# Masked cross-attention with residual, layer norms and quantised LoRA feed-forward

A Trainium2 kernel in raw Bass, and a series of changes to it. Each change is traced through the code, then its result is given.

Setup loads the weights, quantises the feed-forward kernel, adds its LoRA product and broadcasts the bias; `setup_done` then opens a loop over eight batches on each compute engine. The printed shapes give ST = 4, KT = 8, HT = 8 and H = 16, so a batch has NI = 46 projection items and NU = 64 attention units (one head of one 128-row tile). For each unit the tensor engine writes scores into one half of `gp_s`, the vector engine adds the mask and takes the row maximum into `g_s` and `g_max`, the scalar engine applies `Exp`, and the tensor engine transposes and multiplies by `g_v`. After every 16 units a tail runs the output projection, residual, layer norm and feed-forward through `gp_w` into one half of `g_y`, which the sync engine stores. All order between engines comes from counting semaphores, several of which the tensor and scalar engines raise once before the loop.

## The inputs

The reference program's inputs, by name, type and shape:

~~~text
x: float32 [8, 512, 256]
ctx_1024: float32 [8, 1024, 256]
mask_1x1xSxS2_bk1: bool [1, 1, 512, 1024]
L0_xattn_w_q: float32 [256, 1024]
L0_xattn_w_k: float32 [256, 1024]
L0_xattn_w_v: float32 [256, 1024]
L0_xattn_w_o: float32 [1024, 256]
L0_ffn_kernel: float32 [256, 256]
L0_ffn_bias: float32 [256]
L0_ffn_a: float32 [256, 16]
L0_ffn_b: float32 [16, 256]
~~~

## The kernel

This version passes the check below.

~~~python
import concourse.bass as bass
from concourse import mybir
from contextlib import ExitStack
fp32 = mybir.dt.float32
fp16 = mybir.dt.float16
bf16 = mybir.dt.bfloat16
i32 = mybir.dt.int32
u8 = mybir.dt.uint8
ALU = mybir.AluOpType
ACT = mybir.ActivationFunctionType
AX = mybir.AxisListType
P = 128
EPS = 1e-5
QMAX = 7.0
ROUND = 1.5 * 2.0 ** 23
LOWEST = -3.0e38
MASKED = -1.0e30
def xattn_ffn(nc, x, ctx_in, mask, w_q, w_k, w_v, w_o, kern, bias, lora_a, lora_b, out):
    B, S, D = x.shape
    K = ctx_in.shape[1]
    HD = w_q.shape[1]
    DH = 64
    H = HD // DH
    R = lora_a.shape[1]
    ST, KT, DT, HT = S // P, K // P, D // P, HD // P
    SCALE = DH ** -0.5
    x_v = x.rearrange("b (t p) d -> b p t d", p=P)
    out_v = out.rearrange("b (t p) d -> b t p d", p=P)
    ctx_v = ctx_in.rearrange("b (t p) d -> b p t d", p=P)
    mask_v = mask.rearrange("a c (t p) k -> p (a c t) k", p=P)
    es = ExitStack()
    with es:
        def sb(name, shape, dt=fp32):
            return es.enter_context(nc.sbuf_tensor(name, shape, dt))
        def sem(name):
            return es.enter_context(nc.semaphore(name))
        ident = sb("ident", [P, P])
        ones_row = sb("ones_row", [1, P])
        neg_half = sb("neg_half", [P, ST])
        wq = sb("wq", [P, DT, HD])
        wk = sb("wk", [P, DT, HD])
        wv = sb("wv", [P, DT, HD])
        wo = sb("wo", [P, HT, D])
        ffn_w = sb("ffn_w", [P, DT, D])
        ffn_t = sb("ffn_t", [P, DT, D])
        ffn_scale = sb("ffn_scale", [P, 4])
        a_sb = sb("a_sb", [P, DT, R])
        aT = sb("aT", [R, D])
        b_sb = sb("b_sb", [R, D])
        bias_row = sb("bias_row", [1, D])
        bias_all = sb("bias_all", [P, D])
        mask_u8 = sb("mask_u8", [P, ST, K], u8)
        g_mask = sb("g_mask", [P, ST, K])
        g_x = sb("g_x", [P, ST, D])
        g_c = sb("g_c", [P, KT, D])
        g_xn = sb("g_xn", [P, ST, D])
        g_xT = sb("g_xT", [P, DT, S])
        g_cT = sb("g_cT", [P, DT, K])
        g_qT = sb("g_qT", [P, HT, S])
        g_kT = sb("g_kT", [P, HT, K])
        g_v = sb("g_v", [P, KT, H, DH + 1])
        g_s = sb("g_s", [P, K])
        g_p = sb("g_p", [P, K])
        g_pT = sb("g_pT", [P, KT, P])
        g_o = sb("g_o", [P, HD])
        g_oT = sb("g_oT", [P, HT, P])
        g_max = sb("g_max", [P, 2])
        g_nan = sb("g_nan", [P, ST])
        wait_slot = sb("wait_slot", [P, 1])
        g_inv = sb("g_inv", [P, 1])
        stats = sb("stats", [P, ST, 6])
        mean_var = sb("mean_var", [P, ST, 2])
        var_eps = sb("var_eps", [P, ST])
        rstd = sb("rstd", [P, ST])
        g_x1 = sb("g_x1", [P, D])
        g_x1b = sb("g_x1b", [P, D])
        g_x2 = sb("g_x2", [P, D])
        g_x2T = sb("g_x2T", [P, DT, P])
        g_y = sb("g_y", [P, 2, D])
        gp_s = es.enter_context(nc.psum_tensor("gp_s", [P, 2, K], fp32))
        gp_t = [es.enter_context(nc.psum_tensor(f"gp_t{i}", [P, 512], fp32)) for i in range(2)]
        gp_o = es.enter_context(nc.psum_tensor("gp_o", [P, 512], fp32))
        gp_w = es.enter_context(nc.psum_tensor("gp_w", [P, 512], fp32))
        ident_made = sem("ident_made")
        consts_made = sem("consts_made")
        w_loaded = sem("w_loaded")
        ffn_loaded = sem("ffn_loaded")
        mask_loaded = sem("mask_loaded")
        setup_dve = sem("setup_dve")
        ffn_max_part = sem("ffn_max_part")
        ffn_max_all = sem("ffn_max_all")
        aT_made = sem("aT_made")
        aT_copied = sem("aT_copied")
        lora_made = sem("lora_made")
        bias_made = sem("bias_made")
        setup_done = sem("setup_done")
        gx_loaded = sem("gx_loaded")
        gc_loaded = sem("gc_loaded")
        g_dve = sem("g_dve")
        g_var = sem("g_var")
        g_rstd = sem("g_rstd")
        g_xn_made = sem("g_xn_made")
        g_item_made = sem("g_item_made")
        g_item_dve = sem("g_item_dve")
        g_item_act = sem("g_item_act")
        g_scores = sem("g_scores")
        g_masked = sem("g_masked")
        g_probs = sem("g_probs")
        g_probsT = sem("g_probsT")
        g_pT_dve = sem("g_pT_dve")
        g_pT_act = sem("g_pT_act")
        g_pv = sem("g_pv")
        g_inv_made = sem("g_inv_made")
        g_o_made = sem("g_o_made")
        g_tail_made = sem("g_tail_made")
        g_tail_used = sem("g_tail_used")
        g_x1_made = sem("g_x1_made")
        g_x1b_made = sem("g_x1b_made")
        g_x2_made = sem("g_x2_made")
        y_made = sem("y_made")
        y_stored = [sem(f"y_stored{i}") for i in range(2)]
        block = es.enter_context(nc.Block())
        ITEMS = []
        for d in range(DT):
            ITEMS.append(("xT", d, 0))
        for d in range(DT):
            for c in range(K // 512):
                ITEMS.append(("cT", d, c))
        for m in range(HT):
            ITEMS.append(("q", m, 0))
        for m in range(HT):
            for c in range(K // 512):
                ITEMS.append(("k", m, c))
        for t in range(KT):
            for c in range(HD // 512):
                ITEMS.append(("v", t, c))
        NI = len(ITEMS)
        assert NI % 2 == 0
        NU = ST * H
        TAIL = 5
        def item_evacuation(eng, kind, i, j, src, copy, scale_copy):
            if kind == "xT":
                return copy(g_xT[:, i, :], src[:, :])
            if kind == "cT":
                return copy(g_cT[:, i, j * 512:(j + 1) * 512], src[:, :])
            if kind == "q":
                return scale_copy(g_qT[:, i, :], src[:, :])
            if kind == "k":
                return copy(g_kT[:, i, j * 512:(j + 1) * 512], src[:, :])
            n = 512 // DH
            return copy(g_v[:, i, j * n:(j + 1) * n, 0:DH], src[:, :].rearrange("p (h d) -> p h d", h=n))
        @block.sync
        def _(sp):
            sp.dma_start(wq[:, :, :], w_q.rearrange("(t p) n -> p t n", p=P)).then_inc(w_loaded, 16)
            sp.dma_start(wk[:, :, :], w_k.rearrange("(t p) n -> p t n", p=P)).then_inc(w_loaded, 16)
            sp.dma_start(wv[:, :, :], w_v.rearrange("(t p) n -> p t n", p=P)).then_inc(w_loaded, 16)
            sp.dma_start(wo[:, :, :], w_o.rearrange("(t p) n -> p t n", p=P)).then_inc(w_loaded, 16)
            with sp.Fori(0, B) as b:
                sp.wait_ge(y_made, b * ST + 1)
                sp.dma_start(g_x[:, :, :], x_v[b]).then_inc(gx_loaded, 16)
                sp.dma_start(g_c[:, :, :], ctx_v[b]).then_inc(gc_loaded, 16)
                for t in range(ST):
                    sp.wait_ge(y_made, b * ST + (t + 2))
                    sp.dma_start(out_v[b, t], g_y[:, t % 2, :]).then_inc(y_stored[t % 2], 16)
            for i in range(2):
                sp.wait_ge(y_stored[i], 16 * (B * ST // 2 + 1))
        @block.gpsimd
        def _(pool):
            nc.gpsimd.memset(ident[:, :], 0.0).then_inc(ident_made, 1)
            pool.wait_ge(ident_made, 1)
            nc.gpsimd.affine_select(out=ident[:, :], in_=ident[:, :], compare_op=ALU.not_equal, fill=1.0, base=0,
                                    pattern=[[-1, P]], channel_multiplier=1).then_inc(ident_made, 1)
            nc.gpsimd.memset(ones_row[:, :], 1.0).then_inc(consts_made, 1)
            nc.gpsimd.memset(neg_half[:, :], -0.5).then_inc(consts_made, 1)
            nc.gpsimd.memset(g_v[:, :, :, DH:DH + 1], 1.0).then_inc(consts_made, 1)
            pool.wait_ge(ffn_max_part, 1)
            nc.gpsimd.partition_all_reduce(ffn_scale[:, 1:2], ffn_scale[:, 0:1], P,
                                           bass.bass_isa.ReduceOp.max).then_inc(ffn_max_all, 1)
            pool.wait_ge(consts_made, 3)
            pool.wait_ge(setup_done, 1)
            with pool.Fori(0, B) as b:
                pool.wait_ge(g_var, b * (ST + 1) + 1)
                nc.gpsimd.tensor_tensor(rstd[:, :], var_eps[:, :], neg_half[:, :], ALU.pow).then_inc(g_rstd, 1)
                for t in range(ST):
                    pool.wait_ge(g_var, b * (ST + 1) + (t + 2))
                    nc.gpsimd.tensor_tensor(rstd[:, 0:1], var_eps[:, 0:1], neg_half[:, 0:1],
                                            ALU.pow).then_inc(g_rstd, 1)
                    pool.wait_ge(g_x1_made, b * ST + (t + 1))
                    nc.gpsimd.tensor_tensor(g_x1b[:, :], g_x1[:, :], bias_all[:, :], ALU.add).then_inc(g_x1b_made, 1)
        @block.scalar
        def _(act):
            act.dma_start(ffn_w[:, :, :], kern.rearrange("(t p) n -> p t n", p=P)).then_inc(ffn_loaded, 16)
            act.dma_start(a_sb[:, :, :], lora_a.rearrange("(t p) r -> p t r", p=P)).then_inc(ffn_loaded, 16)
            act.dma_start(b_sb[:, :], lora_b).then_inc(ffn_loaded, 16)
            act.dma_start(bias_row[:, :], bias.rearrange("(o n) -> o n", o=1)).then_inc(ffn_loaded, 16)
            act.dma_start(mask_u8[:, :, :], mask_v).then_inc(mask_loaded, 16)
            act.sem_inc(y_stored[0], 16)
            act.sem_inc(y_stored[1], 16)
            act.wait_ge(setup_done, 1)
            with act.Fori(0, B) as b:
                for n in range(1, NI, 2):
                    kind, i, j = ITEMS[n]
                    act.wait_ge(g_item_made, b * NI + (n + 1))
                    item_evacuation(act, kind, i, j, gp_t[1],
                                    lambda o, s: nc.scalar.activation(o, s, ACT.Copy),
                                    lambda o, s: nc.scalar.activation(o, s, ACT.Copy, scale=SCALE)) \
                        .then_inc(g_item_act, 1)
                for u in range(NU):
                    act.wait_ge(g_masked, b * NU + (u + 2))
                    act.wait_ge(g_probsT, b * NU + (u + 1))
                    nc.scalar.activation(g_p[:, :], g_s[:, :], ACT.Exp, bias=g_max[:, 1:2]).then_inc(g_probs, 1)
                    act.wait_ge(g_probsT, b * NU + (u + 2))
                    nc.scalar.activation(g_pT[:, KT // 2:KT, :].rearrange("p t q -> p (t q)"), gp_t[1][:, :],
                                         ACT.Copy).then_inc(g_pT_act, 1)
        @block.vector
        def _(dve):
            chain = [0]
            def link(ins, base=0):
                chain[0] += 1
                ins.then_inc(g_dve, 1)
                dve.wait_ge(g_dve, base + chain[0])
            dve.wait_ge(ffn_loaded, 64)
            nc.vector.tensor_reduce(ffn_scale[:, 0:1], ffn_w[:, :, :].rearrange("p t n -> p (t n)"), AX.X, ALU.max,
                                    apply_absolute_value=True).then_inc(ffn_max_part, 1)
            dve.wait_ge(aT_made, 1)
            nc.vector.tensor_copy(aT[:, :], gp_w[0:R, 0:D]).then_inc(aT_copied, 1)
            dve.wait_ge(ffn_max_all, 1)
            link(nc.vector.tensor_scalar(ffn_scale[:, 2:3], ffn_scale[:, 1:2], 1.0 / QMAX, None, ALU.mult))
            link(nc.vector.reciprocal(ffn_scale[:, 3:4], ffn_scale[:, 2:3]))
            link(nc.vector.tensor_scalar(ffn_t[:, :, :], ffn_w[:, :, :], ffn_scale[:, 3:4], ROUND, ALU.mult, ALU.add))
            link(nc.vector.tensor_scalar(ffn_w[:, :, :], ffn_t[:, :, :], ROUND, QMAX, ALU.subtract, ALU.min))
            link(nc.vector.tensor_scalar(ffn_t[:, :, :], ffn_w[:, :, :], -8.0, ffn_scale[:, 2:3], ALU.max, ALU.mult))
            dve.wait_ge(lora_made, 1)
            nc.vector.tensor_tensor(ffn_w[:, :, :], ffn_t[:, :, :],
                                    gp_o[:, :].rearrange("p (t n) -> p t n", t=DT), ALU.add).then_inc(setup_dve, 1)
            dve.wait_ge(bias_made, 1)
            nc.vector.tensor_copy(bias_all[:, :], gp_w[:, 0:D]).then_inc(setup_dve, 1)
            dve.wait_ge(mask_loaded, 16)
            link(nc.vector.tensor_copy(g_mask[:, :, :], mask_u8[:, :, :]))
            link(nc.vector.tensor_scalar(g_mask[:, :, :], g_mask[:, :, :], MASKED, None, ALU.mult))
            link(nc.vector.tensor_reduce(g_nan[:, :], g_mask[:, :, :], AX.X, ALU.max))
            nc.vector.tensor_scalar(g_nan[:, :], g_nan[:, :], MASKED, 0.0, ALU.mult, ALU.mult).then_inc(setup_dve, 1)
            dve.wait_ge(setup_dve, 3)
            dve.sem_inc(setup_done, 1)
            chain_setup = chain[0]
            LINKS = ST + 1 + NU + ST * 2
            with dve.Fori(0, B) as b:
                chain[0] = 0
                base = b * LINKS + chain_setup
                def link(ins, apart=False):
                    chain[0] += 1
                    ins.then_inc(g_dve, 1)
                    dve.wait_ge(g_dve, base + chain[0])
                    if apart:
                        nc.vector.memset(wait_slot[:, :], 0.0)
                dve.wait_ge(gx_loaded, b * 16 + 16)
                for t in range(ST):
                    ins = nc.vector.bn_stats(stats[:, t, :], g_x[:, t, :])
                    link(ins, t == ST - 1)
                for t in range(ST):
                    ins = nc.vector.bn_aggr(mean_var[:, t, :], stats[:, t, :])
                link(ins)
                nc.vector.tensor_scalar(var_eps[:, :], mean_var[:, :, 1], EPS, None, ALU.add).then_inc(g_var, 1)
                dve.wait_ge(g_rstd, b * (ST + 1) + 1)
                for t in range(ST):
                    nc.vector.tensor_scalar(g_xn[:, t, :], g_x[:, t, :], mean_var[:, t, 0:1], rstd[:, t:t + 1],
                                            ALU.subtract, ALU.mult).then_inc(g_xn_made, 1)
                for n in range(0, NI, 2):
                    kind, i, j = ITEMS[n]
                    dve.wait_ge(g_item_made, b * NI + (n + 1))
                    item_evacuation(dve, kind, i, j, gp_t[0], nc.vector.tensor_copy,
                                    lambda o, s: nc.vector.tensor_scalar(o, s, SCALE, None, ALU.mult)) \
                        .then_inc(g_item_dve, 1)
                def mask_scores(u):
                    t = u // H
                    dve.wait_ge(g_scores, b * NU + (u + 1))
                    dve.wait_ge(g_probs, b * NU + (u + 1))
                    nc.vector.memset(wait_slot[:, :], 0.0)
                    link(nc.vector.tensor_tensor_reduce(
                        out=g_s[:, :], in0=gp_s[:, u % 2, :], in1=g_mask[:, t, :], scale=1.0, scalar=LOWEST,
                        op0=ALU.add, op1=ALU.max, accum_out=g_max[:, 0:1]))
                    nc.vector.tensor_scalar(g_max[:, 1:2], g_max[:, 0:1], -1.0, None, ALU.mult).then_inc(g_masked, 1)
                def norm_heads(u):
                    h = u % H
                    dve.wait_ge(g_pv, b * NU + (u + 1))
                    dve.wait_ge(g_o_made, b * NU + (u + 1))
                    nc.vector.reciprocal(g_inv[:, :], gp_o[:, DH:DH + 1]).then_inc(g_inv_made, 1)
                    dve.wait_ge(g_inv_made, b * NU + (u + 1))
                    nc.vector.tensor_scalar(g_o[:, h * DH:(h + 1) * DH], gp_o[:, 0:DH], g_inv[:, :],
                                            g_nan[:, u // H:u // H + 1], ALU.mult, ALU.add).then_inc(g_o_made, 1)
                mask_scores(0)
                for u in range(NU):
                    dve.wait_ge(g_probsT, b * NU + (u + 2))
                    nc.vector.tensor_copy(g_pT[:, 0:KT // 2, :].rearrange("p t q -> p (t q)"), gp_t[0][:, :]) \
                        .then_inc(g_pT_dve, 1)
                    if u + 1 < NU:
                        mask_scores(u + 1)
                    norm_heads(u)
                    if u % H == H - 1:
                        t = u // H
                        for i in range(2):
                            dve.wait_ge(g_tail_made, b * (ST * TAIL) + (TAIL * t + i + 1))
                            nc.vector.tensor_copy(
                                g_oT[:, i * HT // 2:(i + 1) * HT // 2, :].rearrange("p t q -> p (t q)"),
                                gp_w[:, :]).then_inc(g_tail_used, 1)
                        dve.wait_ge(g_tail_made, b * (ST * TAIL) + (TAIL * t + 3))
                        ins = nc.vector.tensor_tensor(g_x1[:, :], gp_w[:, 0:D], g_x[:, t, :], ALU.add)
                        ins.then_inc(g_x1_made, 1)
                        dve.wait_ge(g_x1_made, b * ST + (t + 1))
                        link(nc.vector.bn_stats(stats[:, 0, :], g_x1[:, :]), True)
                        link(nc.vector.bn_aggr(mean_var[:, 0, :], stats[:, 0, :]))
                        nc.vector.tensor_scalar(var_eps[:, 0:1], mean_var[:, 0, 1:2], EPS, None, ALU.add) \
                            .then_inc(g_var, 1)
                        dve.wait_ge(g_rstd, b * (ST + 1) + (t + 2))
                        nc.vector.tensor_scalar(g_x2[:, :], g_x1[:, :], mean_var[:, 0, 0:1], rstd[:, 0:1],
                                                ALU.subtract, ALU.mult).then_inc(g_x2_made, 1)
                        dve.wait_ge(g_tail_made, b * (ST * TAIL) + (TAIL * t + 4))
                        nc.vector.tensor_copy(g_x2T[:, :, :].rearrange("p t q -> p (t q)"), gp_w[:, 0:D]) \
                            .then_inc(g_tail_used, 1)
                        dve.wait_ge(g_tail_made, b * (ST * TAIL) + (TAIL * t + 5))
                        dve.wait_ge(g_x1b_made, b * ST + (t + 1))
                        dve.wait_ge(y_stored[t % 2], b * (16 * ST // 2) + 16 * (t // 2 + 1))
                        nc.vector.tensor_tensor(g_y[:, t % 2, :], gp_w[:, 0:D], g_x1b[:, :], ALU.add) \
                            .then_inc(y_made, 1)
                assert chain[0] == LINKS, (chain[0], LINKS)
        @block.tensor
        def _(pe):
            pe.wait_ge(ident_made, 2)
            pe.wait_ge(ffn_loaded, 64)
            for d in range(DT):
                mm = nc.tensor.transpose(gp_w[0:R, d * P:(d + 1) * P], a_sb[:, d, :], ident[:, :])
            mm.then_inc(aT_made, 1)
            pe.wait_ge(aT_copied, 1)
            for d in range(DT):
                mm = nc.tensor.matmul(gp_o[:, d * D:(d + 1) * D], aT[:, d * P:(d + 1) * P], b_sb[:, :],
                                      start=True, stop=True)
            mm.then_inc(lora_made, 1)
            pe.wait_ge(consts_made, 3)
            nc.tensor.matmul(gp_w[:, 0:D], ones_row[:, :], bias_row[:, :], start=True, stop=True) \
                .then_inc(bias_made, 1)
            pe.wait_ge(w_loaded, 64)
            pe.wait_ge(setup_done, 1)
            pe.sem_inc(g_item_dve, 1)
            pe.sem_inc(g_item_act, 1)
            pe.sem_inc(g_probs, 1)
            pe.sem_inc(g_masked, 1)
            pe.sem_inc(y_made, 1)
            pe.sem_inc(g_probsT, 1)
            pe.sem_inc(g_o_made, 1)
            with pe.Fori(0, B) as b:
                for n, (kind, i, j) in enumerate(ITEMS):
                    dst = gp_t[n % 2]
                    pe.wait_ge(g_item_dve if n % 2 == 0 else g_item_act, b * (NI // 2) + (n // 2 + 1))
                    if kind == "xT":
                        for t in range(ST):
                            if i == 0:
                                pe.wait_ge(g_xn_made, b * ST + (t + 1))
                            mm = nc.tensor.transpose(dst[:, t * P:(t + 1) * P], g_xn[:, t, i * P:(i + 1) * P],
                                                     ident[:, :])
                    elif kind == "cT":
                        pe.wait_ge(gc_loaded, b * 16 + 16)
                        for t in range(4):
                            mm = nc.tensor.transpose(dst[:, t * P:(t + 1) * P],
                                                     g_c[:, 4 * j + t, i * P:(i + 1) * P], ident[:, :])
                    else:
                        if kind == "q" and i == 0:
                            pe.wait_ge(g_item_dve, b * (NI // 2) + (n // 2 + 1))
                            pe.wait_ge(g_item_act, b * (NI // 2) + (n // 2 + 1))
                        w, mov = {"q": (wq, g_xT), "k": (wk, g_cT), "v": (g_cT, wv)}[kind]
                        for d in range(DT):
                            if kind == "v":
                                mm = nc.tensor.matmul(dst[:, :], g_cT[:, d, i * P:(i + 1) * P],
                                                      wv[:, d, j * 512:(j + 1) * 512],
                                                      start=(d == 0), stop=(d == DT - 1))
                            else:
                                mm = nc.tensor.matmul(dst[:, :], w[:, d, i * P:(i + 1) * P],
                                                      mov[:, d, j * 512:(j + 1) * 512],
                                                      start=(d == 0), stop=(d == DT - 1))
                    mm.then_inc(g_item_made, 1)
                pe.wait_ge(g_item_dve, b * (NI // 2) + (NI // 2 + 1))
                pe.wait_ge(g_item_act, b * (NI // 2) + (NI // 2 + 1))
                def scores(u):
                    t, h = u // H, u % H
                    lo = DH * (h % 2)
                    for c in range(K // 512):
                        mm = nc.tensor.matmul(gp_s[:, u % 2, c * 512:(c + 1) * 512],
                                              g_qT[lo:lo + DH, h // 2, t * P:(t + 1) * P],
                                              g_kT[lo:lo + DH, h // 2, c * 512:(c + 1) * 512], start=True, stop=True)
                    mm.then_inc(g_scores, 1)
                pe.wait_ge(g_masked, b * NU + 1)
                scores(0)
                for u in range(NU):
                    if u + 1 < NU:
                        pe.wait_ge(g_masked, b * NU + (u + 1))
                        scores(u + 1)
                    pe.wait_ge(g_probs, b * NU + (u + 2))
                    for k in range(KT):
                        mm = nc.tensor.transpose(gp_t[k // 4][:, k % 4 * P:(k % 4 + 1) * P], g_p[:, k * P:(k + 1) * P],
                                                 ident[:, :])
                    mm.then_inc(g_probsT, 1)
                    pe.wait_ge(g_pT_dve, b * NU + (u + 1))
                    pe.wait_ge(g_pT_act, b * NU + (u + 1))
                    pe.wait_ge(g_o_made, b * NU + (u + 1))
                    for k in range(KT):
                        mm = nc.tensor.matmul(gp_o[:, 0:DH + 1], g_pT[:, k, :], g_v[:, k, u % H, :],
                                              start=(k == 0), stop=(k == KT - 1))
                    mm.then_inc(g_pv, 1)
                    if u % H == H - 1:
                        t = u // H
                        pe.wait_ge(g_o_made, b * NU + (u + 2))
                        for i in range(2):
                            if i == 0:
                                pe.wait_ge(y_made, b * ST + (t + 1))
                            else:
                                pe.wait_ge(g_tail_used, b * (ST * 3) + (3 * t + 1))
                            for m in range(HT // 2):
                                c = i * HT // 2 + m
                                mm = nc.tensor.transpose(gp_w[:, m * P:(m + 1) * P], g_o[:, c * P:(c + 1) * P],
                                                         ident[:, :])
                            mm.then_inc(g_tail_made, 1)
                        pe.wait_ge(g_tail_used, b * (ST * 3) + (3 * t + 2))
                        for m in range(HT):
                            mm = nc.tensor.matmul(gp_w[:, 0:D], g_oT[:, m, :], wo[:, m, :], start=(m == 0),
                                                  stop=(m == HT - 1))
                        mm.then_inc(g_tail_made, 1)
                        pe.wait_ge(g_x1_made, b * ST + (t + 1))
                        pe.wait_ge(g_x2_made, b * ST + (t + 1))
                        for d in range(DT):
                            mm = nc.tensor.transpose(gp_w[:, d * P:(d + 1) * P], g_x2[:, d * P:(d + 1) * P],
                                                     ident[:, :])
                        mm.then_inc(g_tail_made, 1)
                        pe.wait_ge(g_tail_used, b * (ST * 3) + (3 * t + 3))
                        for d in range(DT):
                            mm = nc.tensor.matmul(gp_w[:, 0:D], g_x2T[:, d, :], ffn_w[:, d, :], start=(d == 0),
                                                  stop=(d == DT - 1))
                        mm.then_inc(g_tail_made, 1)
_INS = ['x', 'ctx_1024', 'mask_1x1xSxS2_bk1', 'L0_xattn_w_q', 'L0_xattn_w_k', 'L0_xattn_w_v', 'L0_xattn_w_o',
        'L0_ffn_kernel', 'L0_ffn_bias', 'L0_ffn_a', 'L0_ffn_b']
_OUTS = [((8, 512, 256), 'float32')]
def kernel(**inputs):
    import numpy as _np
    import concourse.bacc as _bacc
    from concourse import mybir as _mybir
    from concourse.bass_utils import run_bass_kernel_spmd as _run
    nc = _bacc.Bacc("TRN2", target_bir_lowering=False, num_devices=1)
    arrays, args = {}, []
    for name in _INS:
        a = _np.ascontiguousarray(inputs[name])
        if a.dtype == _np.bool_:
            pass
        arrays[f"in_{name}_dram"] = a
        args.append(nc.dram_tensor(f"in_{name}_dram", a.shape, _mybir.dt.from_np(a.dtype), kind="ExternalInput").ap())
    for i, (shape, dtype) in enumerate(_OUTS):
        dt = _mybir.dt.from_np(_np.dtype(dtype))
        args.append(nc.dram_tensor(f"out_{i}_dram", shape, dt, kind="ExternalOutput").ap())
    xattn_ffn(nc, *args)
    r = _run(nc, [arrays], core_ids=[0])
    got = tuple(r.results[0][f"out_{i}_dram"] for i in range(len(_OUTS)))
    return got[0]
~~~

## The check

Each version is built for the chip and then run in the instruction-level simulator with its race detector on. The run must end, and the outputs must be finite and agree with the reference within bounds. A version can fail by a data race (a PSUM bank conflict among them), a semaphore race, a deadlock, NaN or inf, wrong values, a read of memory that it has not written, or a refusal by the build. The simulator fills memory that was never written with NaN and refuses most reads of bytes that still belong to an earlier tile.

## Change 1, to the kernel above

~~~diff
--- before.py
+++ after.py
@@ -156,11 +156,11 @@
             sp.dma_start(wv[:, :, :], w_v.rearrange("(t p) n -> p t n", p=P)).then_inc(w_loaded, 16)
             sp.dma_start(wo[:, :, :], w_o.rearrange("(t p) n -> p t n", p=P)).then_inc(w_loaded, 16)
             with sp.Fori(0, B) as b:
-                sp.wait_ge(y_made, b * ST + 1)
+                sp.wait_ge(y_made, b * ST)
                 sp.dma_start(g_x[:, :, :], x_v[b]).then_inc(gx_loaded, 16)
                 sp.dma_start(g_c[:, :, :], ctx_v[b]).then_inc(gc_loaded, 16)
                 for t in range(ST):
-                    sp.wait_ge(y_made, b * ST + (t + 2))
+                    sp.wait_ge(y_made, b * ST + (t + 1))
                     sp.dma_start(out_v[b, t], g_y[:, t % 2, :]).then_inc(y_stored[t % 2], 16)
             for i in range(2):
                 sp.wait_ge(y_stored[i], 16 * (B * ST // 2 + 1))
@@ -206,7 +206,7 @@
                                     lambda o, s: nc.scalar.activation(o, s, ACT.Copy, scale=SCALE)) \
                         .then_inc(g_item_act, 1)
                 for u in range(NU):
-                    act.wait_ge(g_masked, b * NU + (u + 2))
+                    act.wait_ge(g_masked, b * NU + (u + 1))
                     act.wait_ge(g_probsT, b * NU + (u + 1))
                     nc.scalar.activation(g_p[:, :], g_s[:, :], ACT.Exp, bias=g_max[:, 1:2]).then_inc(g_probs, 1)
                     act.wait_ge(g_probsT, b * NU + (u + 2))
@@ -343,8 +343,6 @@
             pe.sem_inc(g_item_dve, 1)
             pe.sem_inc(g_item_act, 1)
             pe.sem_inc(g_probs, 1)
-            pe.sem_inc(g_masked, 1)
-            pe.sem_inc(y_made, 1)
             pe.sem_inc(g_probsT, 1)
             pe.sem_inc(g_o_made, 1)
             with pe.Fori(0, B) as b:
@@ -387,7 +385,7 @@
                                               g_qT[lo:lo + DH, h // 2, t * P:(t + 1) * P],
                                               g_kT[lo:lo + DH, h // 2, c * 512:(c + 1) * 512], start=True, stop=True)
                     mm.then_inc(g_scores, 1)
-                pe.wait_ge(g_masked, b * NU + 1)
+                pe.wait_ge(g_masked, b * NU)
                 scores(0)
                 for u in range(NU):
                     if u + 1 < NU:
@@ -410,7 +408,7 @@
                         pe.wait_ge(g_o_made, b * NU + (u + 2))
                         for i in range(2):
                             if i == 0:
-                                pe.wait_ge(y_made, b * ST + (t + 1))
+                                pe.wait_ge(y_made, b * ST + t)
                             else:
                                 pe.wait_ge(g_tail_used, b * (ST * 3) + (3 * t + 1))
                             for m in range(HT // 2):
~~~

The change drops the initial `pe.sem_inc` of `g_masked` and `y_made` and lowers every wait on them by one, except the `g_masked` wait before `scores(u + 1)`. Two things are to be checked: whether that unchanged wait can always be met by `mask_scores(u)` without a cycle, and whether the lowered `y_made` waits still protect `g_x`, `g_y` and `gp_w`.

`pe.wait_ge(g_masked, b * NU + (u + 1))` now counts u + 1 real passes in this batch, so `scores(u + 1)` follows `mask_scores(u)`. That pass needs `scores(u)`, issued before this wait, and `g_probs` at 64b + u + 1, which is the initial one plus `Exp` through unit u − 1. For u ≥ 1 it stands, in vector order, behind the `g_pT` copy of unit u − 1 and ahead of `norm_heads(u - 1)`. The copy needs only the transposes of u − 1, which the tensor engine issues before this wait. Nothing it needs lies behind `scores(u + 1)`, so no cycle closes.

Every `y_made` count now comes from a `g_y` add. The reload of `g_x` waits for 4b, all four adds of every earlier batch; each tile's `g_x1` add, the last reader of its slice, is awaited through `g_x1_made` before that. The store of tile t waits for 4b + t + 1, which includes its own add. The `g_o` transposes wait for 4b + t, which includes the last add that read `gp_w`. At zero, the earlier readers of `gp_w` are setup copies, finished before `setup_done`.

Verdict: it passes the check.

Result: the version passed the check.

## Change 2, on top of change 1

~~~diff
--- before.py
+++ after.py
@@ -14,7 +14,6 @@
 QMAX = 7.0
 ROUND = 1.5 * 2.0 ** 23
 LOWEST = -3.0e38
-MASKED = -1.0e30
 def xattn_ffn(nc, x, ctx_in, mask, w_q, w_k, w_v, w_o, kern, bias, lora_a, lora_b, out):
     B, S, D = x.shape
     K = ctx_in.shape[1]
@@ -65,7 +64,6 @@
         g_o = sb("g_o", [P, HD])
         g_oT = sb("g_oT", [P, HT, P])
         g_max = sb("g_max", [P, 2])
-        g_nan = sb("g_nan", [P, ST])
         wait_slot = sb("wait_slot", [P, 1])
         g_inv = sb("g_inv", [P, 1])
         stats = sb("stats", [P, ST, 6])
@@ -118,7 +116,7 @@
         g_x1b_made = sem("g_x1b_made")
         g_x2_made = sem("g_x2_made")
         y_made = sem("y_made")
-        y_stored = [sem(f"y_stored{i}") for i in range(2)]
+        y_stored = sem("y_stored")
         block = es.enter_context(nc.Block())
         ITEMS = []
         for d in range(DT):
@@ -161,9 +159,8 @@
                 sp.dma_start(g_c[:, :, :], ctx_v[b]).then_inc(gc_loaded, 16)
                 for t in range(ST):
                     sp.wait_ge(y_made, b * ST + (t + 1))
-                    sp.dma_start(out_v[b, t], g_y[:, t % 2, :]).then_inc(y_stored[t % 2], 16)
-            for i in range(2):
-                sp.wait_ge(y_stored[i], 16 * (B * ST // 2 + 1))
+                    sp.dma_start(out_v[b, t], g_y[:, t % 2, :]).then_inc(y_stored, 16)
+            sp.wait_ge(y_stored, 16 * (B * ST + 2))
         @block.gpsimd
         def _(pool):
             nc.gpsimd.memset(ident[:, :], 0.0).then_inc(ident_made, 1)
@@ -194,8 +191,7 @@
             act.dma_start(b_sb[:, :], lora_b).then_inc(ffn_loaded, 16)
             act.dma_start(bias_row[:, :], bias.rearrange("(o n) -> o n", o=1)).then_inc(ffn_loaded, 16)
             act.dma_start(mask_u8[:, :, :], mask_v).then_inc(mask_loaded, 16)
-            act.sem_inc(y_stored[0], 16)
-            act.sem_inc(y_stored[1], 16)
+            act.sem_inc(y_stored, 32)
             act.wait_ge(setup_done, 1)
             with act.Fori(0, B) as b:
                 for n in range(1, NI, 2):
@@ -237,9 +233,8 @@
             nc.vector.tensor_copy(bias_all[:, :], gp_w[:, 0:D]).then_inc(setup_dve, 1)
             dve.wait_ge(mask_loaded, 16)
             link(nc.vector.tensor_copy(g_mask[:, :, :], mask_u8[:, :, :]))
-            link(nc.vector.tensor_scalar(g_mask[:, :, :], g_mask[:, :, :], MASKED, None, ALU.mult))
-            link(nc.vector.tensor_reduce(g_nan[:, :], g_mask[:, :, :], AX.X, ALU.max))
-            nc.vector.tensor_scalar(g_nan[:, :], g_nan[:, :], MASKED, 0.0, ALU.mult, ALU.mult).then_inc(setup_dve, 1)
+            nc.vector.tensor_scalar(g_mask[:, :, :], g_mask[:, :, :], LOWEST, -LOWEST, ALU.mult, ALU.mult) \
+                .then_inc(setup_dve, 1)
             dve.wait_ge(setup_dve, 3)
             dve.sem_inc(setup_done, 1)
             chain_setup = chain[0]
@@ -286,8 +281,8 @@
                     dve.wait_ge(g_o_made, b * NU + (u + 1))
                     nc.vector.reciprocal(g_inv[:, :], gp_o[:, DH:DH + 1]).then_inc(g_inv_made, 1)
                     dve.wait_ge(g_inv_made, b * NU + (u + 1))
-                    nc.vector.tensor_scalar(g_o[:, h * DH:(h + 1) * DH], gp_o[:, 0:DH], g_inv[:, :],
-                                            g_nan[:, u // H:u // H + 1], ALU.mult, ALU.add).then_inc(g_o_made, 1)
+                    nc.vector.tensor_scalar(g_o[:, h * DH:(h + 1) * DH], gp_o[:, 0:DH], g_inv[:, :], None,
+                                            ALU.mult).then_inc(g_o_made, 1)
                 mask_scores(0)
                 for u in range(NU):
                     dve.wait_ge(g_probsT, b * NU + (u + 2))
@@ -319,7 +314,7 @@
                             .then_inc(g_tail_used, 1)
                         dve.wait_ge(g_tail_made, b * (ST * TAIL) + (TAIL * t + 5))
                         dve.wait_ge(g_x1b_made, b * ST + (t + 1))
-                        dve.wait_ge(y_stored[t % 2], b * (16 * ST // 2) + 16 * (t // 2 + 1))
+                        dve.wait_ge(y_stored, b * (16 * ST) + 16 * (t + 1))
                         nc.vector.tensor_tensor(g_y[:, t % 2, :], gp_w[:, 0:D], g_x1b[:, :], ALU.add) \
                             .then_inc(y_made, 1)
                 assert chain[0] == LINKS, (chain[0], LINKS)
@@ -389,7 +384,7 @@
                 scores(0)
                 for u in range(NU):
                     if u + 1 < NU:
-                        pe.wait_ge(g_masked, b * NU + (u + 1))
+                        pe.wait_ge(g_masked, b * NU + u)
                         scores(u + 1)
                     pe.wait_ge(g_probs, b * NU + (u + 2))
                     for k in range(KT):
~~~

The change merges the two `y_stored` semaphores, scales `g_mask` by `LOWEST` and `-LOWEST`, removes `g_nan`, and lowers one `g_masked` wait. Two things are to be checked: whether the count on the shared `y_stored` proves that the store from the reused half of `g_y` has landed, and whether the new `g_mask` values yield correct, finite results through `Exp` and `g_inv`.

The add for tile n = 4b + t waits for `y_stored` at 16(n + 1); 32 of that is initial, leaving 16(n − 1) to come from stores. Stores n − 2 and n − 1 may both be in flight. The Trainium skill, "DMA: Bandwidth & Descriptors", says a 128-partition transfer posts +1 from each of 16 independent engines and that two transfers sharing a semaphore can fill each other's count. Eight engines done with both stores supply 16 while eight others have finished neither, so the count does not prove that the reused half has landed. That first matters at n = 2, deep in the first batch.

`g_mask` is 0 or 1 before the setup `tensor_scalar`. A masked 1 becomes −3.0e38, then is multiplied by 3.0e38; −9e76 is outside fp32, so minus infinity is stored. `mask_scores(0)` reads `g_mask[:, t, :]` as `in1`, long before any output add.

The check admits no infinity, so this read breaks it first. On a chip a row with an unmasked column would come to no harm from this: its maximum is finite and `Exp` of minus infinity is 0.

Verdict: it produces NaN or inf.

Result: the version produced NaN or inf.

~~~text
NonfiniteError: g_mask has 110720 nonfinite elements, 84.47265625%
~~~

## Change 3, to the kernel above

~~~diff
--- before.py
+++ after.py
@@ -206,7 +206,7 @@
                                     lambda o, s: nc.scalar.activation(o, s, ACT.Copy, scale=SCALE)) \
                         .then_inc(g_item_act, 1)
                 for u in range(NU):
-                    act.wait_ge(g_masked, b * NU + (u + 2))
+                    act.wait_ge(g_masked, b * NU + (u + 1))
                     act.wait_ge(g_probsT, b * NU + (u + 1))
                     nc.scalar.activation(g_p[:, :], g_s[:, :], ACT.Exp, bias=g_max[:, 1:2]).then_inc(g_probs, 1)
                     act.wait_ge(g_probsT, b * NU + (u + 2))
~~~

The change lowers by one the count of `g_masked` that the scalar engine awaits before the `Exp` activation, leaving the initial `pe.sem_inc` in place. Two things are to be checked: whether `Exp` for unit `u` reads `g_s` and `g_max` only after `mask_scores(u)` has written them, and whether `g_probs` still tells `mask_scores(u + 1)` that `g_s` may be overwritten.

`pe.sem_inc(g_masked, 1)` puts the count at 1 before any unit, and in batch 0 the wait in front of `Exp` for unit 0 is now `b * NU + (u + 1)`, also 1. The second wait, `g_probsT` at 1, is met by its own initial increment. On the scalar queue the preceding instruction is the evacuation of item 45. The writer of `g_s` comes later: `scores(0)` waits for `g_item_act` at 24, which needs that same evacuation to finish; then two matmuls run, and only then can `mask_scores(0)` pass `g_scores` at 1 and write. `Exp` stands next in its queue with every wait met, so it reads `g_s` before its first write. `g_max[:, 1:2]`, its bias, is unwritten as well.

`mask_scores(u + 1)` waits for `g_probs` at 64b + u + 2, which is the initial one plus `Exp` through unit u. That count still proves `Exp` for u has finished before the next overwrite. It says nothing of whether `Exp` read the right data, and for unit 0 it reads a `g_s` that no instruction has filled.

Verdict: it reads memory that it has not written, or goes out of bounds.

Result: the version read memory that it had not written, or went out of bounds.

~~~text
RuntimeError: Attempt to read data for sbuf tensor g_s (id: 31) accessed memory that's uninitialized
~~~

## Change 4, on top of change 1

~~~diff
--- before.py
+++ after.py
@@ -275,7 +275,6 @@
                     t = u // H
                     dve.wait_ge(g_scores, b * NU + (u + 1))
                     dve.wait_ge(g_probs, b * NU + (u + 1))
-                    nc.vector.memset(wait_slot[:, :], 0.0)
                     link(nc.vector.tensor_tensor_reduce(
                         out=g_s[:, :], in0=gp_s[:, u % 2, :], in1=g_mask[:, t, :], scale=1.0, scalar=LOWEST,
                         op0=ALU.add, op1=ALU.max, accum_out=g_max[:, 0:1]))
@@ -286,8 +285,8 @@
                     dve.wait_ge(g_o_made, b * NU + (u + 1))
                     nc.vector.reciprocal(g_inv[:, :], gp_o[:, DH:DH + 1]).then_inc(g_inv_made, 1)
                     dve.wait_ge(g_inv_made, b * NU + (u + 1))
-                    nc.vector.tensor_scalar(g_o[:, h * DH:(h + 1) * DH], gp_o[:, 0:DH], g_inv[:, :],
-                                            g_nan[:, u // H:u // H + 1], ALU.mult, ALU.add).then_inc(g_o_made, 1)
+                    nc.vector.tensor_scalar(g_o[:, h * DH:(h + 1) * DH], gp_o[:, 0:DH], g_inv[:, :], None,
+                                            ALU.mult).then_inc(g_o_made, 1)
                 mask_scores(0)
                 for u in range(NU):
                     dve.wait_ge(g_probsT, b * NU + (u + 2))
@@ -389,7 +388,7 @@
                 scores(0)
                 for u in range(NU):
                     if u + 1 < NU:
-                        pe.wait_ge(g_masked, b * NU + (u + 1))
+                        pe.wait_ge(g_masked, b * NU + u)
                         scores(u + 1)
                     pe.wait_ge(g_probs, b * NU + (u + 2))
                     for k in range(KT):
~~~

The change removes the `wait_slot` memset from `mask_scores`, drops the `g_nan` operand from `norm_heads`, and lowers the `g_masked` wait before `scores(u + 1)`. Two things are to be checked: whether `tensor_tensor_reduce` builds and stays ordered directly behind the `g_scores` and `g_probs` waits, and whether `g_o` matches the reference without `g_nan` added.

`dve.wait_ge(g_scores, ...)` and `dve.wait_ge(g_probs, ...)` are statements of the vector stream, and the `tensor_tensor_reduce` behind them keeps its operands. The removed memset wrote only `wait_slot`, which no line reads, and carried no `then_inc`; the `g_y` add already stands directly behind three waits. The first wait proves that `scores(u)` has filled its half of `gp_s`. The second proves that `Exp` for u − 1 has read `g_s` and `g_max`. The Trainium skill, "VectorE: DVE Perf Modes", counts a wait among the instructions that the sequencer handles alone, so the form builds and both orders stay.

In `g_nan`, a row with an unmasked column has maximum 0, and 0 times `MASKED` times 0.0 is a zero, so adding it changes no value of `g_o`. A fully masked row gives infinity times zero, NaN, in the version it starts from; the check admits only finite outputs, so its inputs hold no such row.

The lowered wait, 64b + u with no initial increment, still counts `mask_scores(u - 1)`, the last reader of the half that `scores(u + 1)` writes. At u = 0 it counts all 64 passes of each earlier batch.

Verdict: it passes the check.

Result: the version passed the check.

## Change 5, to the kernel above

~~~diff
--- before.py
+++ after.py
@@ -391,7 +391,7 @@
                 scores(0)
                 for u in range(NU):
                     if u + 1 < NU:
-                        pe.wait_ge(g_masked, b * NU + (u + 1))
+                        pe.wait_ge(g_masked, b * NU + u)
                         scores(u + 1)
                     pe.wait_ge(g_probs, b * NU + (u + 2))
                     for k in range(KT):
@@ -410,7 +410,7 @@
                         pe.wait_ge(g_o_made, b * NU + (u + 2))
                         for i in range(2):
                             if i == 0:
-                                pe.wait_ge(y_made, b * ST + (t + 1))
+                                pe.wait_ge(y_made, b * ST + t)
                             else:
                                 pe.wait_ge(g_tail_used, b * (ST * 3) + (3 * t + 1))
                             for m in range(HT // 2):
~~~

The change lowers by one the tensor engine's `g_masked` wait before `scores(u + 1)` and its `y_made` wait before the `g_o` transposes, keeping both initial increments. Two things are to be checked: whether `mask_scores(u - 1)` has finished reading its `gp_s` half before `scores(u + 1)` overwrites it, and whether the previous tile's `g_y` add has read `gp_w` before those transposes write it.

With the initial one, `g_masked` at 64b + u proves real passes only through unit u − 2, while `scores(u + 1)` overwrites the half that `mask_scores(u - 1)` reads. One trip earlier, though, the tensor engine waited for `g_probs` at 64b + u + 1, the initial one plus `Exp` through u − 1. That `Exp` waited for `g_masked` at 64b + u + 1, the initial one plus passes through u − 1. At u = 0 the unchanged `pe.wait_ge(g_masked, b * NU + 1)` before `scores(0)` covers every earlier batch. The half is free each time.

`y_made` at 4b + t likewise proves adds only through tile t − 2. Before the transposes of tile t ≥ 1 the tensor engine also waits for `g_o_made` at 64b + u + 2, with u = 16t + 15. That `norm_heads(u)` follows the add of tile t − 1 by sixteen units on the vector queue, which is strict FIFO by the Trainium skill, "PSUM — Partial Sum Buffer", so the add has read `gp_w`. At t = 0 the load of `g_x` waited for 4b + 1, one plus all earlier adds, and the whole batch depends on that load.

Verdict: it passes the check.

Result: the version passed the check.

## Change 6, on top of change 1

~~~diff
--- before.py
+++ after.py
@@ -256,7 +256,8 @@
                 dve.wait_ge(gx_loaded, b * 16 + 16)
                 for t in range(ST):
                     ins = nc.vector.bn_stats(stats[:, t, :], g_x[:, t, :])
-                    link(ins, t == ST - 1)
+                    link(ins)
+                dve.wait_ge(setup_done, 1)
                 for t in range(ST):
                     ins = nc.vector.bn_aggr(mean_var[:, t, :], stats[:, t, :])
                 link(ins)
@@ -275,7 +276,7 @@
                     t = u // H
                     dve.wait_ge(g_scores, b * NU + (u + 1))
                     dve.wait_ge(g_probs, b * NU + (u + 1))
-                    nc.vector.memset(wait_slot[:, :], 0.0)
+                    dve.wait_ge(setup_done, 1)
                     link(nc.vector.tensor_tensor_reduce(
                         out=g_s[:, :], in0=gp_s[:, u % 2, :], in1=g_mask[:, t, :], scale=1.0, scalar=LOWEST,
                         op0=ALU.add, op1=ALU.max, accum_out=g_max[:, 0:1]))
@@ -389,7 +390,7 @@
                 scores(0)
                 for u in range(NU):
                     if u + 1 < NU:
-                        pe.wait_ge(g_masked, b * NU + (u + 1))
+                        pe.wait_ge(g_masked, b * NU + u)
                         scores(u + 1)
                     pe.wait_ge(g_probs, b * NU + (u + 2))
                     for k in range(KT):
~~~

The change replaces the `wait_slot` memsets before the batch-start `bn_aggr` and in `mask_scores` with waits on `setup_done`, and lowers one `g_masked` wait. Two things are to be checked: whether `bn_aggr` builds behind the new wait and reads `stats` only after `bn_stats` completes, and whether `tensor_tensor_reduce` builds behind its waits and stays ordered after `g_scores` and `g_probs`.

Each of the four `bn_stats` goes through `link(ins)`, which increments `g_dve` and waits for it at once. LINKS is 4 + 1 + 64 + 8 = 77 and setup makes 8 links, so the last wait is for 77b + 12, the completion of the fourth `bn_stats`. The added `dve.wait_ge(setup_done, 1)` is already met: the vector engine itself ran `dve.sem_inc(setup_done, 1)` before the loop. It blocks nothing, and `bn_aggr` keeps its operands behind ordinary waits of the stream, so it builds and reads finished `stats`.

In `mask_scores` the waits on `g_scores` and `g_probs` still stand ahead of `tensor_tensor_reduce`, with a third, satisfied wait between. Three waits in a row already precede the `g_y` add. The memset that goes wrote only `wait_slot`, which no line reads, and signalled nothing. The reduce therefore still follows `scores(u)` and `Exp` for u − 1, and since the memset was never a link, 77 stays right.

The lowered `g_masked` wait counts 64b + u real passes, so `mask_scores(u - 1)` has released the half that `scores(u + 1)` writes.

Verdict: it passes the check.

Result: the version passed the check.

## Change 7, on top of change 1

~~~diff
--- before.py
+++ after.py
@@ -389,7 +389,7 @@
                 scores(0)
                 for u in range(NU):
                     if u + 1 < NU:
-                        pe.wait_ge(g_masked, b * NU + (u + 1))
+                        pe.wait_ge(g_masked, b * NU + u)
                         scores(u + 1)
                     pe.wait_ge(g_probs, b * NU + (u + 2))
                     for k in range(KT):
~~~

The change lowers by one the count of `g_masked` that the tensor engine awaits before `scores(u + 1)`. Two things are to be checked: whether the new count means that `mask_scores(u - 1)` has finished reading the `gp_s` half that `scores(u + 1)` overwrites, and whether that also holds at `u = 0`, where the half was last used by the previous batch.

`g_masked` has no initial increment here; only the `tensor_scalar` at the end of `mask_scores` raises it. That instruction comes after `link` has waited for `tensor_tensor_reduce`, the sole reader of `gp_s`. A count of 64b + u therefore means that passes through unit u − 1 of batch b have finished reading. `scores(u + 1)` writes half (u + 1) % 2, whose last reader is `mask_scores(u - 1)`, so the count covers exactly what it must. `mask_scores(u)` may now run alongside, but it reads half u % 2; each half holds 1024 fp32 values, two whole 2 KiB banks, so the two engines touch different banks.

At u = 0 the wait is 64b. Half 1 was last read by unit 63 of the previous batch, since 63 is odd, and that pass is the 64b-th increment. In batch 0 the wait is for 0 and half 1 has had no reader. `mask_scores(u)` itself waits for `g_scores` at 64b + u + 1, raised by the last matmul of `scores(u)`, so running one unit ahead does not let it read a half that is not yet written.

Verdict: it passes the check.

Result: the version passed the check.

## Change 8, on top of change 7

~~~diff
--- before.py
+++ after.py
@@ -250,9 +250,9 @@
                 def link(ins, apart=False):
                     chain[0] += 1
                     ins.then_inc(g_dve, 1)
+                    if apart:
+                        dve.wait_ge(setup_done, 1)
                     dve.wait_ge(g_dve, base + chain[0])
-                    if apart:
-                        nc.vector.memset(wait_slot[:, :], 0.0)
                 dve.wait_ge(gx_loaded, b * 16 + 16)
                 for t in range(ST):
                     ins = nc.vector.bn_stats(stats[:, t, :], g_x[:, t, :])
~~~

The change makes `link` with `apart` set wait on `setup_done` before its `g_dve` wait, in place of the `wait_slot` memset after it. Two things are to be checked: whether `bn_aggr` builds with the `g_dve` wait directly in front of it, and whether at both `apart` calls it reads `stats` only after the preceding `bn_stats` has completed.

Inside `link` the instruction gets `then_inc(g_dve, 1)`, then for an `apart` call the stream holds `dve.wait_ge(setup_done, 1)` and `dve.wait_ge(g_dve, base + chain[0])`. Both are statements of the vector stream, and `bn_aggr` follows with unchanged operands. The first wait is already met, because this engine ran `dve.sem_inc(setup_done, 1)` before the loop and nothing lowers it. The memset that goes wrote only `wait_slot`, which no line reads, and raised no semaphore. So `bn_aggr` builds behind a plain wait.

`g_dve` is raised only through `link`, and each call waits for its own count, so one increment at most is outstanding and the count is exact. At the batch start the fourth `bn_stats` makes it base + 4, and the wait asks for base + 4 before `bn_aggr` reads `stats`. In the tail of tile 0, five links and 17 mask passes precede, so `bn_stats` on `g_x1` is link 23 and the wait asks for base + 23. At both calls the `bn_stats` has completed when `bn_aggr` starts, and the total stays at 77 links for the assertion.

Verdict: it passes the check.

Result: the version passed the check.
